# A change to a kernel

A Trainium2 kernel in raw Bass. Each change is traced through the code before it is run; then its result is given, and at the end why.

## The inputs

From the reference program:

~~~python
kernel_name = 'mk_conv_attn_hybrid_d2_conv_nhwc128_r2_4745e6'
~~~

The reference program's inputs, by name, type and shape:

~~~text
x: float32 [8, 32, 32, 64]
L0_conv_kernel: float32 [3, 3, 64, 64]
L0_conv_bias: float32 [64]
L0_conv_offset_w: float32 [3, 3, 64, 18]
L0_conv_offset_b: float32 [18]
L1_attn_Wq: float32 [64, 64]
L1_attn_bq: float32 [64]
L1_attn_Wk: float32 [64, 64]
L1_attn_bk: float32 [64]
L1_attn_Wv: float32 [64, 64]
L1_attn_bv: float32 [64]
L1_ffn_gate_w: float32 [32, 64]
L1_ffn_gate_b: float32 [32]
L1_ffn_weight1: float32 [32, 65, 256]
L1_ffn_weight2: float32 [32, 257, 64]
~~~

## The kernel

This version passes the check below. Parts that the changes do not touch are left out, as marked.

~~~python
from contextlib import ExitStack
import numpy as np
import concourse.bass as bass
from concourse import mybir
F32 = mybir.dt.float32
BF16 = mybir.dt.bfloat16
I32 = mybir.dt.int32
ALU = mybir.AluOpType
ACT = mybir.ActivationFunctionType
AX = mybir.AxisListType
B, H, W, C = 8, 32, 32, 64
T = H * W
P = 128
NT = T // P
BR = P // W
K = 3
NCH = NT + 1
HALO = 3
PR = 38
OCH = 2 * K * K
HB = 512
E, HID, TOP = 32, 256, 8
# ... lines 23 to 27 left out
NEG = -2.0 ** 43
ONE = 1
KINDS = 6
PW = BR * W
PIECES = T // PW
REACH = 5
# ... lines 34 to 49 left out
ACT_AT = dict(
# ... lines 51 to 54 left out
    rows=[-122, -118, -77, -72, -63, -59, -53, -48],
    half=[-50, 0],
# ... lines 57 to 87 left out
SP_AT = dict(
    second=[-160],
    tents=[-156],
# ... lines 91 to 94 left out
def constants():
    p = np.arange(P)
    r, w = p // W, p % W
    ident = np.eye(P)
    same = (p[:, None] // 2 == p[None, :] // 2) * 0.5
    diff = same * np.where(p[:, None] % 2 == 0, 1.0, -1.0)
    xbase = (w[:, None, None] + (np.arange(K) - 1)[None, :, None] - np.arange(W)[None, None, :]).reshape(P, -1)
    mask = np.where(p[None, :] > p[:, None], NEG, 0.0)
    half = np.full((P, NT), -0.5)
# ... lines 104 to 121 left out
def build(nc, dram, out):
    table, at = constants()
    x_blk = dram["x"].rearrange("b (t r) w c -> b (r w) t c", r=BR)
    near = nc.dram_tensor("near", (B, PIECES, K * K, KINDS * PW), F32, kind="Internal").ap()
    images = nc.dram_tensor("images", (B, C, T), F32, kind="Internal").ap()
    shifts = nc.dram_tensor("shifts", (B, P, 2 * P), F32, kind="Internal").ap()
    with ExitStack() as ctx:
        def sb(name, shape, dt=F32):
            return ctx.enter_context(nc.sbuf_tensor(name, shape, dt))
        def sem(name):
            return ctx.enter_context(nc.semaphore(name))
        const = sb("const", [P, table.shape[1]])
        def cst(name):
            return const[:, at[name][0]:at[name][1]]
# ... lines 136 to 140 left out
        s_past = sem("s_past")
        psum = ctx.enter_context(nc.psum_tensor("psum", [P, 8, HB], F32))
        ln2 = sb("ln2", [P, B, NT, C])
        logit_rows = sb("logits", [P, NG, T])
        logits = [logit_rows[:, g, :] for g in range(NG)]
        pm = sb("pm", [P, NG, T])
        with ExitStack() as conv:
# ... lines 148 to 151 left out
            img = csb("img", [P, 2, PR, W])
# ... lines 153 to 155 left out
            prep = Offsets(csb, csem, cst, psum, tok, img, flag, near, images, shifts, x_blk, s_past)
            convolve_and_attend(nc, dram, cst, const, at, psum, tok, x_blk, prep, near, images, shifts, img, flag, kern,
# ... lines 158 to 162 left out
        s_w = sem("s_w")
        lhs = sb("lhs", [C + 1, E, E])
        route(nc, dram, cst, psum, ln2, logits, pm, lhs, w1, w2, b2, pick, s_w, s_past)
        expert_out = sb("expert_out", [P, NG, GI, C])
        mlp(nc, cst, psum, w1, w2, b2, pick, s_w, lhs, expert_out)
        combine(nc, psum, tok, pm, expert_out, out)
class Offsets:
    def __init__(self, sb, sem, cst, psum, tok, img, flag, near, images, shifts, x_blk, s_past):
        self.cst, self.psum, self.tok, self.img, self.flag = cst, psum, tok, img, flag
        self.near, self.images, self.shifts, self.x_blk, self.s_past = near, images, shifts, x_blk, s_past
        self.ow_pair = sb("ow_pair", [P, K, 32])
        self.ow_last = sb("ow_last", [C, K, 32])
        self.ob = sb("ob", [P, 1])
        self.offT = sb("offT", [P, 2, P])
# ... lines 177 to 201 stand in the diff
        sync.wait_ge(self.s["off_sb"], b + 1)
        sync.dma_start(self.shifts[b].rearrange("p (h q) -> p h q", h=2), self.offT[:, :, :]).then_inc(self.s_shift[b % 2], 16)
# ... lines 204 to 213 stand in the diff
            ins = pe.transpose(self.psum[:, 0, q * P:(q + 1) * P],
                               self.tok[:, b, 2 * q:2 * q + 2, :].rearrange("p t c -> p (t c)"), self.cst("ident"))
        ins.then_inc(self.s["x_t"], 1)
    def keep_raw(self, eng, b, h):
        eng.wait_ge(self.s["x_t"], b + 1)
        if b >= 2:
# ... lines 220 to 231 stand in the diff
        dve.wait_ge(self.s["st"], 2 * b + 2)
# ... lines 233 to 268 stand in the diff
                pe.matmul(offP[32 * j:32 * j + 32, :].rearrange("m (h w) -> m h w", w=W)[:, :, a:z],
                          ow_pair[:, kx, :],
                          img[:, u, 8 * j + 2:8 * j + 10, a + kx - 1:z + kx - 1],
                          start=(n == 0), stop=False)
        for n, kx in enumerate((0, 2, 1)):
            a, z = max(0, 1 - kx), min(W, W + 1 - kx)
            for j in range(4):
                ins = pe.matmul(offP[32 * j:32 * j + 32, :].rearrange("m (h w) -> m h w", w=W)[:, :, a:z],
                                ow_last[:, kx, :],
                                img[0:C, u, 8 * j + 4:8 * j + 12, a + kx - 1:z + kx - 1],
                                start=False, stop=(n == K - 1))
        ins.then_inc(self.s["off_mm"], 1)
    def leave(self, act, b):
        act.wait_ge(self.s["off_mm"], b + 1)
        if b > 0:
            act.wait_ge(self.s["t_raw"], b)
            act.wait_ge(self.s_shift[(b - 1) % 2], 16 * ((b - 1) // 2 + 1))
            act.wait_ge(self.s["mx"], b)
        act.activation(self.offT[:, :, :], self.psum[:, 0, 0:2 * P].rearrange("p (h q) -> p h q", h=2), ACT.Identity,
                       bias=self.ob[:, 0:1]).then_inc(self.s["off_sb"], 1)
# ... lines 289 to 295 stand in the diff
                          kinds.unsqueeze(1).to_broadcast([P, 2, KINDS, PW]),
                          ALU.add).then_inc(self.s["t_raw"], 1)
        dve.tensor_reduce(self.mx[:, b:b + 1], self.offT[:, :, :], AX.XY, ALU.max,
                          apply_absolute_value=True).then_inc(self.s["mx"], 1)
    def tent(self, act, b, step):
        now = self.tents[:, :, PW:]
# ... lines 302 to 304 left out
        else:
            act.wait_ge(self.s["t_abs"], b + 1)
            act.activation(now, now, ACT.Relu, bias=1.0, scale=-1.0).then_inc(self.s["t_ok"], 1)
    def largest_of_all(self, dve):
        dve.wait_ge(self.s["mx"], B)
        dve.tensor_reduce(self.mx[:, B:B + 1], self.mx[:, 0:B], AX.X, ALU.max).then_inc(self.s["m1"], 1)
    def largest_in_row(self, pe):
        pe.wait_ge(self.s["m1"], 1)
        pe.transpose(self.psum[0:1, 0, 0:P], self.mx[:, B:B + 1], self.cst("ident")).then_inc(self.s["m2"], 1)
    def largest_shift(self, dve):
        dve.wait_ge(self.s["m2"], 1)
        dve.tensor_reduce(self.mrow[:, 0:1], self.psum[0:1, 0, 0:P].rearrange("p (j c) -> p j c", c=32)[:, :, 0:K * K],
                          AX.XY, ALU.max).then_inc(self.s["m3"], 1)
        dve.wait_ge(self.s["m3"], 1)
        dve.tensor_scalar(self.flag[:, :], self.mrow[:, 0:1], LIMIT, None, ALU.is_ge).then_inc(self.s["m4"], 1)
def convolve_and_attend(nc, dram, cst, const, at, psum, tok, x_blk, prep, near, images, shifts, img, flag, kern, kbias, wqk,
                        wv, bv, gate, ln2, logits, pm, s_past):
    ident, mask = cst("ident"), cst("mask")
    DEEP = 4
    XN = NT * K * K * W
    KX = K * W
    NG4 = B * PIECES
    STG, RING, ZRING = 3, 4, 3
    RROWS = RING * BR
    DIAG = (RROWS + 1) * W
    WN = K * REACH * RROWS * W
    with ExitStack() as ctx:
        def sb(name, shape, dt=F32):
            return ctx.enter_context(nc.sbuf_tensor(name, shape, dt))
        def sem(name):
            return ctx.enter_context(nc.semaphore(name))
        stage = sb("stage", [P, STG, K, KINDS, PW])
        wring = sb("wring", [P, WN + DIAG])
        zring = sb("zring", [P, ZRING, BR, K * C])
        conv_sb = sb("conv_sb", [P, HB])
        exact = sb("exact", [P, 2, 2, P], BF16)
        norm = Norm(sb, sem, cst, "an", s_past)
        norm2 = Norm(sb, sem, cst, "rn", s_past)
        ln = sb("ln", [P, 2, NT, C])
        channels = sb("channels", [P, T])
        lnT = channels[0:C + 1, :]
        rows4 = sb("rows4", [P, T // 4])
        qT = sb("qT", [P, T])
        kT = sb("kT", [P, T])
# ... lines 349 to 356 left out
        s = {n: sem("c_" + n) for n in names}
        s_const, s_rest, s_late = sem("s_const"), sem("s_rest"), sem("s_late")
        s_again = sem("c_again")
# ... lines 360 to 362 left out
        soon = (prep.ow_pair[:, :, :].rearrange("p a b -> p (a b)"), prep.ow_last[:, :, :].rearrange("p a b -> p (a b)"),
# ... lines 364 to 366 left out
        s_ones, s_exact = sem("c_ones"), sem("c_exact")
        f = {n: sem("f_" + n) for n in "both abs tx w_ok z_mm z_sb mm conv_ok xo".split()}
        s_stage = [sem(f"f_stage{n}") for n in range(STG)]
        flat_stage = stage.rearrange("p s k n q -> p (s k n q)")
        choice = Choice(sb, sem, "r0", logits[0], pm[:, 0, :], [flat_stage[:, n * T:(n + 1) * T] for n in range(3)])
# ... lines 372 to 418 left out
        def bank_free(pe, names, a, n, beside, lone=None):
# ... lines 420 to 423 left out
            if name == "turn":
                pe.wait_ge(prep.s["raw_lo"], b + 1)
                pe.wait_ge(prep.s["raw_hi"], b + 1)
            if name == "groups":
                pe.wait_ge(prep.s["gcp"], b + 1)
            if name == "offsets":
                pe.wait_ge(prep.s["off_sb"], b + 1)
            if name == "mix":
                pe.wait_ge(f["z_sb"], PIECES * b + i + 1)
            if name == "norm":
                pe.wait_ge(s["lnT"], ONE + b + 1)
# ... lines 435 to 447 left out
        def mix_piece(pe, m, bank, done):
            ks, cs = pieces[m]
            for n, c in enumerate(range(cs.start, cs.stop)):
                width = (ks.stop - ks.start) * K * C
                rhs = kp[:, 0:2, :] if ks.start == 0 else kp[:, 2, :]
                first = BR * c + ks.start
                ins = pe.matmul(psum[:, bank, n * width:(n + 1) * width],
                                img[:, 0, first:first + BR, :].rearrange("c r w -> c (r w)"), rhs,
                                start=True, stop=True)
            ins.then_inc(done, 1)
        def keep_piece(act, m, bank, done):
# ... lines 459 to 461 left out
            act.activation(mix[:, ks, cs, :], psum[:, bank, 0:n].rearrange("p (k c f) -> p k c f", **shape),
                           ACT.Copy).then_inc(done, 1)
# ... lines 464 to 469 left out
        def load_flag(eng):
            return eng.value_load(flag[0:1, 0:1], min_val=0, max_val=1)
        def image(a):
            return a if isinstance(a, int) else a - B
        def keep_logits(sync, a):
            g, r = divmod(a % B, GI)
            sync.wait_ge(s["lg_sb"], ONE + a + 1)
            for j in range(4):
                sync.dma_start(logits[g][E * r:E * r + E, j * (T // 4):(j + 1) * (T // 4)],
# ... lines 479 to 486 stand in the diff
                taps = near[b, p, K * kx:K * kx + K, :].rearrange("a n -> (a n)").unsqueeze(0)
                sync.dma_start(stage[W * kx:W * kx + W, q % STG].rearrange("p k n q -> p (k n q)"),
                               taps.to_broadcast([W, K * KINDS * PW])).then_inc(s_stage[q % STG], 16)
        def normed(a):
# ... lines 491 to 493 left out
        def pool_prepare(pool, b, n):
            if n in POOL_AT["normalise"]:
                prep.normalise(pool, b)
        def pool_attention(pool, a, n):
            if n in POOL_AT["centre"]:
                norm.centre(pool, tok[:, image(a)], a, s["ln"])
            if n in POOL_AT["norm"]:
# ... lines 501 to 503 left out
                pool.tensor_tensor(tok[:, image(a)], tok[:, image(a)], bv[:, :].unsqueeze(1).to_broadcast([P, NT, C]),
# ... lines 505 to 512 left out
        def column_tents(act, q, step):
            dx = stage[0:KX, q % STG, :, 0, :]
            if step == 0:
                act.wait_ge(s_stage[q % STG], K * 16 * (q // STG + 1))
                act.activation(dx, dx, ACT.Abs, bias=cst("negx")[0:KX, 0:1]).then_inc(f["abs"], 1)
            else:
                act.wait_ge(f["abs"], q + 1)
                act.activation(dx, dx, ACT.Relu, bias=1.0, scale=-1.0).then_inc(f["tx"], 1)
        def keep_rows(act, q):
# ... lines 522 to 524 left out
            act.activation(zring[0:KX, q % ZRING].rearrange("p (s e) f -> p e s f", e=2),
                           psum[0:KX, 0:2, 0:2 * K * C].rearrange("p e (s f) -> p e s f", s=2),
                           ACT.Copy).then_inc(f["z_sb"], 1)
        def conv_leave(act, b, half):
            act.wait_ge(f["mm"], 2 * PIECES * b + (10 if half == 0 else 2 * PIECES))
            if b > 0:
                act.wait_ge(f["xo"], b)
            rows = slice(C * half, C * half + C)
            act.activation(conv_sb[rows, :], psum[rows, 2 + half, :], ACT.Identity,
                           bias=kbias[rows, 0:1]).then_inc(f["conv_ok"], 1)
        def conv_sum(dve, b, half):
            rows, others = slice(C * half, C * half + C), slice(C - C * half, P - C * half)
            dve.wait_ge(f["conv_ok"], 2 * b + half + 1)
            dve.tensor_tensor(conv_sb[rows, :], psum[others, 2 + half, :], conv_sb[rows, :], ALU.add).then_inc(f["both"], 1)
        def act_leave(act, a, n):
# ... lines 540 to 543 left out
            act.activation(pT[:, t % DEEP, j * P:(j + nb) * P], psum[:, prob_bank(n, a), 0:nb * P],
                           ACT.Copy).then_inc(s["pe"], 1)
        def keep_channels(act, done):
            blocks = lnT[0:C, :].rearrange("c (q h p) -> c q h p", h=2, p=P)
            for h in range(2):
                ins = act.activation(blocks[:, :, h, :], psum[C * h:C * h + C, 4, :].rearrange("c (q p) -> c q p", p=P),
                                     ACT.Copy)
            ins.then_inc(done, 1)
        def act_prepare(act, b, n):
            if n in ACT_AT["raw"]:
                prep.keep_raw(act, b, 0)
            if n in ACT_AT["leave"]:
                prep.leave(act, b)
            if n in ACT_AT["tent"]:
                prep.tent(act, b, ACT_AT["tent"].index(n))
        def act_convolve(act, b, n):
# ... lines 560 to 563 left out
            if n in ACT_AT["rows"]:
                keep_rows(act, PIECES * b + ACT_AT["rows"].index(n))
            if n in ACT_AT["half"]:
                conv_leave(act, b, ACT_AT["half"].index(n))
        def act_attention(act, a, n):
            if n in ACT_AT["norm"]:
                act.wait_ge(s["xt"], ONE + a + 1)
                act.wait_ge(s["qk"], ONE + a)
                keep_channels(act, s["lnT"])
            if n in ACT_AT["query"]:
                act.wait_ge(s["qk"], ONE + a + 1)
                for h in range(2):
                    act.activation(qT[C * h:C * h + C, :], wide(0, a)[0:C, :], ACT.Copy, scale=scale).then_inc(s["q_sb"], 1)
            if n in ACT_AT["prob"]:
                act_leave(act, a, ACT_AT["prob"].index(n))
            if n in ACT_AT["exp"]:
                t = ACT_AT["exp"].index(n)
                act.wait_ge(s["mx"], ONE + a * NT + t + 1)
# ... lines 582 to 585 left out
                act.activation(prob[:, t % 2, 0:(t + 1) * P].rearrange("p (h k) -> p h k", k=row_half(t)),
                               score_rows(t, a), ACT.Exp,
                               bias=negmax[:, t:t + 1], accum_out=rsum[:, 0, t:t + 1]).then_inc(s["ex"], 1)
# ... lines 589 to 591 left out
            if n in ACT_AT["logits"]:
                act.wait_ge(s["lg"], ONE + a + 1)
                act.wait_ge(s["lg_ok"], ONE + 64 * a)
                act.activation(rows4[:, :], psum[:, 4, 0:T // 4], ACT.Copy).then_inc(s["lg_sb"], 1)
            if n in ACT_AT["out"]:
                act.wait_ge(s["pv"], ONE + (a + 1) * (NT // 2))
                act.wait_ge(s["ot"], ONE + a)
                act.activation(oT[:, :], psum[:, 7, :], ACT.Copy).then_inc(s["oT"], 1)
        def dve_prepare(dve, b, n):
            if n in DVE_AT["raw"]:
                prep.keep_raw(dve, b, 1)
            if n in DVE_AT["statistics"]:
# ... lines 604 to 609 stand in the diff
                    prep.largest_of_all(dve)
        def dve_convolve(dve, b, n):
            if n in DVE_AT["weights"]:
                g, ky = divmod(DVE_AT["weights"].index(n), K)
                weights(dve, PIECES * b + g, ky)
            if n in DVE_AT["sum"]:
                conv_sum(dve, b, DVE_AT["sum"].index(n))
            if n in DVE_AT["tokens"]:
                dve.wait_ge(f["xo"], b + 1)
                add_halves(dve, b, s["x1"])
                if b == B - 1:
                    prep.largest_shift(dve)
        def dve_attention(dve, a, n):
# ... lines 623 to 638 left out
            if n in DVE_AT["max"]:
                t = DVE_AT["max"].index(n)
                dve.wait_ge(s["sc"], ONE + 2 * (a * NT + t + 1))
                dve.tensor_reduce(negmax[:, t:t + 1], score_rows(t, a), AX.XY, ALU.max,
                                  negate=True).then_inc(s["mx"], 1)
# ... lines 644 to 646 left out
            if n in DVE_AT["weigh"]:
                dve.wait_ge(s["ot"], ONE + a + 1)
                dve.wait_ge(s["rs"], ONE + a + 1)
                for h in range(2):
                    dve.tensor_tensor(att[:, h::2, :], psum[:, 7 - h, 0:NT // 2 * C].rearrange("p (t f) -> p t f", f=C),
                                      rsum[:, 1, h::2].unsqueeze(2).to_broadcast([P, NT // 2, C]),
                                      ALU.mult).then_inc(s["at"], 1)
# ... lines 654 to 669 left out
        def weights(dve, q, ky):
            rows = wring[0:KX, 0:WN].rearrange("p (k d r) -> p k d r", k=K, d=REACH)
            place = slice(q % RING * PW, (q % RING + 1) * PW)
# ... lines 673 to 676 left out
            dve.tensor_tensor(rows[:, ky, :, place], stage[0:KX, q % STG, ky, 1:, :],
                              stage[0:KX, q % STG, ky, 0, :].unsqueeze(1).to_broadcast([KX, REACH, PW]),
                              ALU.mult).then_inc(f["w_ok"], 1)
        def pe_score(pe, a, t):
# ... lines 681 to 686 stand in the diff
            parts = 2 if t > 2 else 1
            n = half // parts
            for c in range(parts):
                for h in ((1,) if t == 0 else (1, 0)):
                    bank = score_bank(t, a) + (0 if t == 0 else h)
                    first = (0 if t == 0 else h * half) + c * n
# ... lines 693 to 696 left out
            for h in range(2):
                ins = pe.matmul(psum[:, score_bank(t, a) + (0 if t == 0 else 1), half - P:half], exact[C:P, h, 0, :],
                                exact[C:P, h, 1, :], start=False, stop=(h == 1))
            ins.then_inc(s["sc"], 1 if t > 0 else 2)
        def pe_turn_prob(pe, a, n):
            t, j, nb = chunks[n]
            pe.wait_ge(s["ex"], ONE + a * NT + t + 1)
            for m in range(nb):
                ins = pe.transpose(psum[:, prob_bank(n, a), m * P:(m + 1) * P],
                                   prob[:, t % 2, (j + m) * P:(j + m + 1) * P], ident)
# ... lines 707 to 718 left out
        def to_channels(pe, src, done):
            for q in range(NT // 2):
                ins = pe.transpose(psum[:, 4, q * P:(q + 1) * P],
                                   src[:, 2 * q:2 * q + 2, :].rearrange("p t c -> p (t c)"), ident)
            ins.then_inc(done, 1)
        def pe_prepare(pe, b, n):
            if n in PE_AT["turn"]:
                bank_free(pe, in_z, b, n, True)
                prep.to_channels(pe, b)
            if n in PE_AT["groups"]:
                bank_free(pe, in_z, b, n, True)
                prep.group_sums(pe, b)
            if n in PE_AT["offsets"]:
                bank_free(pe, in_z, b, n, True)
                if b == 0:
                    pe.wait_ge(s_rest, 16 * (1 + len(soon)))
                    pe.wait_ge(s_late, 16 * len(late))
                prep.offsets(pe, b)
        def pe_convolve(pe, b, n, touched):
# ... lines 738 to 740 left out
            if n in PE_AT["pair"]:
                i = PE_AT["pair"].index(n)
                conv_pair(pe, b, i, touched)
                if b == B - 1 and i == 2 * PIECES - 1:
                    pe.wait_ge(f["z_sb"], NG4)
                    prep.largest_in_row(pe)
            if n in PE_AT["back"]:
                conv_back(pe, b)
        def pe_attention(pe, a, n, beside=True):
            if n in PE_AT["norm"]:
                pe.wait_ge(s["ln"], ONE + a + 1)
                bank_free(pe, in_s, a, n, beside)
                pe.sem_inc(s_past, 1)
# ... lines 754 to 759 stand in the diff
                                    start=True, stop=True)
                ins.then_inc(s["qk"], 1)
            if n in PE_AT["score"]:
                t = PE_AT["score"].index(n)
# ... lines 764 to 778 left out
            if n in PE_AT["gate"]:
                pe.wait_ge(s["lnT2"], ONE + a + 1)
                bank_free(pe, in_s, a, n, beside)
                for j in range(4):
                    ins = pe.matmul(psum[E * j:E * j + E, 4, 0:T // 4], gate[:, :], lnT[:, j * (T // 4):(j + 1) * (T // 4)],
# ... lines 784 to 794 left out
        def mix_rows(pe, q):
            b, g = divmod(q, PIECES)
            for n in range(2):
                for kx in range(K):
                    for e in range(2):
                        row = HALO - e + BR * g + 2 * n + e
                        ins = pe.matmul(psum[W * kx:W * kx + W, e, n * K * C:(n + 1) * K * C],
                                        img[C * e:C * e + C, b % 2, row, :], kern[C * e:C * e + C, kx, :],
                                        start=True, stop=True)
            ins.then_inc(f["z_mm"], 1)
        def row_products(i, touched):
            found = []
            for ky in range(K):
                for half in range(2):
                    for e in range(2):
                        y = 2 * i + e
                        first = y - ky - 1
                        lo, hi = max(first, 16 * half), min(first + REACH, 16 * half + 16)
# ... lines 813 to 844 left out
        def fast_path_over(eng):
            eng.wait_ge(s["lg_ok"], ONE + 64 * B)
            eng.wait_ge(s["ln2"], ONE + B)
            eng.wait_ge(choice.s_tk, 1)
        def sync_again(sync):
# ... lines 850 to 854 left out
            for b in range(B):
                sync.wait_ge(s["g_x1"], ONE + b)
                sync.dma_start(prep.rows(0), images[b].rearrange("c (h w) -> c h w", w=W)).then_inc(s["g_img"], 16)
                sync.dma_start(img[C:P, 0, HALO - 1:HALO - 1 + H, :],
                               images[b].rearrange("c (h w) -> c h w", w=W)).then_inc(s["g_img"], 16)
                sync.dma_start(prep.offT[:, :, :], shifts[b].rearrange("p (h q) -> p h q", h=2)).then_inc(s["g_img"], 16)
# ... lines 861 to 876 left out
        def act_again(act):
            fast_path_over(act)
            with act.Fori(0, B) as b:
# ... lines 880 to 882 left out
                act.activation(slow_x, slow_x, ACT.Relu, bias=1.0, scale=-1.0).then_inc(s["g_tent"], 1)
# ... lines 884 to 888 left out
                with act.Fori(0, NT // 2) as jt:
                    for h in range(2):
# ... lines 891 to 894 left out
                        act.activation(gy, gy, ACT.Relu, bias=1.0, scale=-1.0).then_inc(s["g_y"], 1)
                        for k in range(K):
                            for c in range(NCH):
# ... lines 898 to 900 left out
                                act.activation(gT[:, c, :, :].rearrange("p x q -> p (x q)"),
                                               psum[:, 0, 0:K * P], ACT.Copy).then_inc(s["g_ev"], 1)
                        act.wait_ge(s["g_mm"], ONE + (bt + 1) * K)
                        act.activation(conv_sb[C * h:C * h + C, bass.ds(jt * P, P)], psum[0:C, 2, 0:P],
                                       ACT.Identity, bias=kbias[0:C, 0:1]).then_inc(s["g_conv"], 1)
# ... lines 906 to 909 left out
        def dve_again(dve):
            fast_path_over(dve)
            dve.wait_ge(s_again, 16 * (B + 1))
            with dve.Fori(0, B) as b:
# ... lines 914 to 921 left out
                with dve.Fori(0, NT) as t:
# ... lines 923 to 930 left out
                    for k in range(K):
                        for c in range(NCH):
                            dve.wait_ge(s["g_tp"], ONE + bt * K * NCH + (k * NCH + c))
                            dve.tensor_tensor(
# ... lines 935 to 937 left out
                                .to_broadcast([P, K, BR, W]), ALU.mult).then_inc(s["g_w"], 1)
# ... lines 939 to 948 left out
        def pe_again(pe):
            fast_path_over(pe)
            with pe.Fori(0, B) as b:
# ... lines 952 to 982 left out
                for q in range(4):
                    ins = pe.transpose(psum[:, 3, q * P:(q + 1) * P], conv_sb[:, q * P:(q + 1) * P], ident)
# ... lines 985 to 989 left out
        def unless_near(eng, again):
            eng.wait_ge(prep.s["m4"], 1)
            large = load_flag(eng)
            with eng.If(large < 1):
                eng.nop()
            with eng.Else():
                again(eng)
        touched = [set() for _ in range(B)]
        with nc.Block() as block:
            @block.sync
            def _(sync):
                for b in range(2):
                    prep.load(sync, b)
                for name, dst in zip(late_names, late):
                    sync.dma_start(dst, dram[name]).then_inc(s_late, 16)
                for b in range(2, B):
                    prep.load(sync, b)
                for x in starts[0::3]:
                    sync.sem_inc(x, ONE)
                for turn in turns(SP_AT):
                    for n in range(STEPS):
                        for b, at in images_at(SP_AT, turn, n):
                            if at in SP_AT["second"]:
                                prep.second_half(sync, b)
                            if at in SP_AT["tents"]:
                                prep.keep_tents(sync, b)
# ... lines 1016 to 1019 left out
                for n in range(2):
                    sync.wait_ge(prep.s_img[n], 16 * (B // 2))
                    sync.wait_ge(prep.s_shift[n], 16 * (B // 2))
                sync.wait_ge(s["lg_ok"], ONE + 64 * B)
                unless_near(sync, sync_again)
            @block.gpsimd
# ... lines 1026 to 1035 stand in the diff
                        for b, at in images_at(POOL_AT, turn, n):
                            pool_prepare(pool, b, at)
                            pool_attention(pool, b, at)
                unless_near(pool, pool_again)
            @block.scalar
            def _(act):
                act.dma_start(const[:, 0:early], dram["const"][:, 0:early]).then_inc(s_const, 16)
                act.dma_start(const[:, early:], dram["const"][:, early:]).then_inc(s_rest, 16)
# ... lines 1044 to 1049 stand in the diff
                            act_prepare(act, b, at)
                            act_convolve(act, b, at)
                            act_attention(act, b, at)
                            if b == B - 1 and at == ACT_CHOICE:
                                choice.exponentials(act)
                unless_near(act, act_again)
            @block.vector
            def _(dve):
# ... lines 1058 to 1067 stand in the diff
                            dve_prepare(dve, b, at)
                            dve_convolve(dve, b, at)
                            dve_attention(dve, b, at)
                            if b == B - 1 and at in DVE_CHOICE:
                                dve_choice(dve, DVE_CHOICE.index(at))
                unless_near(dve, dve_again)
# ... lines 1074 to 1081 stand in the diff
                            pe_prepare(pe, b, at)
                            pe_convolve(pe, b, at, touched[b])
                            pe_attention(pe, b, at)
                unless_near(pe, pe_again)
class Norm:
    def __init__(self, sb, sem, cst, tag, s_past):
        self.tmp = sb(tag + "_tmp", [P, 2, NT, C])
        self.small = sb(tag + "_small", [P, 3, NT])
        self.half = cst("half")
        self.s_past = s_past
        (self.s_sum, self.s_mean, self.s_xc, self.s_sq, self.s_var, self.s_eps,
         self.s_rstd) = (sem(f"{tag}_{n}") for n in ("sum", "mean", "xc", "sq", "var", "eps", "rstd"))
    def sums(self, dve, src, b):
        small = self.small
        dve.tensor_reduce(small[:, 0, :], src, AX.X, ALU.add).then_inc(self.s_sum, 1)
        dve.wait_ge(self.s_sum, b + 1)
        dve.tensor_scalar(small[:, 0, :], small[:, 0, :], -1.0 / C, None, ALU.mult).then_inc(self.s_mean, 1)
# ... lines 1099 to 1102 left out
    def centre(self, pool, src, b, done):
# ... lines 1104 to 1107 left out
        pool.tensor_tensor(xc, src, small[:, 0, :].unsqueeze(2).to_broadcast([P, NT, C]), ALU.add).then_inc(self.s_xc, 1)
        pool.wait_ge(self.s_xc, b + 1)
        pool.tensor_tensor(sq, xc, xc, ALU.mult).then_inc(self.s_sq, 1)
    def finish(self, pool, dst, b, done, free, uses):
# ... lines 1112 to 1114 left out
        pool.tensor_scalar(small[:, 2, :], small[:, 1, :], 1.0 / C, LN_EPS, ALU.mult, ALU.add).then_inc(self.s_eps, 1)
        pool.wait_ge(self.s_eps, b + 1)
        pool.tensor_tensor(small[:, 2, :], small[:, 2, :], self.half, ALU.pow).then_inc(self.s_rstd, 1)
        pool.wait_ge(self.s_rstd, b + 1)
        pool.wait_ge(free, uses)
        pool.tensor_tensor(dst, xc, small[:, 2, :].unsqueeze(2).to_broadcast([P, NT, C]), ALU.mult).then_inc(done, 1)
class Choice:
    def __init__(self, sb, sem, tag, logits, pm, work):
# ... lines 1123 to 1126 left out
        (self.s_mx, self.s_ex, self.s_rc, self.s_pr, self.s_top, self.s_rep,
         self.s_tk) = (sem(f"{tag}_{n}") for n in ("mx", "ex", "rc", "pr", "top", "rep", "tk"))
    def largest(self, dve):
        dve.tensor_reduce(self.nmx[:, :], self.logits, AX.X, ALU.max, negate=True).then_inc(self.s_mx, 1)
    def exponentials(self, act, run=0):
        act.wait_ge(self.s_mx, run + 1)
        act.activation(self.ex, self.logits, ACT.Exp, bias=self.nmx[:, 0:1],
                       accum_out=self.tsum[:, 0:1]).then_inc(self.s_ex, 1)
    def probabilities(self, dve, run=0):
# ... lines 1136 to 1138 left out
        dve.tensor_scalar(self.pr, self.ex, self.tsum[:, 1:2], None, ALU.mult).then_inc(self.s_pr, 1)
# ... lines 1140 to 1145 left out
    def keep(self, dve, run=0):
        dve.wait_ge(self.s_rep, run + 1)
        dve.scalar_tensor_tensor(self.pm, self.left, 0.0, self.pr, ALU.is_lt, ALU.mult).then_inc(self.s_tk, 1)
def route(nc, dram, cst, psum, ln2, logits, pm, lhs, w1, w2, b2, pick, s_w, s_past):
    ident = cst("ident")
    with ExitStack() as ctx:
        def sb(name, shape, dt=F32):
            return ctx.enter_context(nc.sbuf_tensor(name, shape, dt))
        def sem(name):
            return ctx.enter_context(nc.semaphore(name))
        work = sb("work", [P, 3, T])
        choice = Choice(sb, sem, "r1", logits[1], pm[:, 1, :], [work[:, n, :] for n in range(3)])
        takenT = sb("takenT", [P, NG, NT, P])
        s = {n: sem("r_" + n) for n in "pad tt tT po pT".split()}
        with nc.Block() as block:
# ... lines 1161 to 1181 left out
            def _(act):
                choice.exponentials(act)
                act.wait_ge(s["pad"], 2)
                for g in range(NG):
                    act.wait_ge(s["tt"], g + 1)
                    act.activation(takenT[:, g].rearrange("p a q -> p (a q)"),
                                   psum[:, 2 * g:2 * g + 2, :].rearrange("p a q -> p (a q)"),
                                   ACT.Copy).then_inc(s["tT"], 1)
                    act.wait_ge(s["po"], g + 1)
                    for h in range(2):
                        act.activation(lhs[0:C, :, g * GI + h:(g + 1) * GI:2].rearrange("c e q -> c q e"),
                                       psum[C * h:C * h + C, 4 + g, 0:GI // 2 * E]
                                       .rearrange("c (q e) -> c q e", e=E), ACT.Copy).then_inc(s["pT"], 1)
# ... lines 1195 to 1213 left out
def mlp(nc, cst, psum, w1, w2, b2, pick, s_w, lhs, expert_out):
    ident = cst("ident")
    QN = P // E
    NI = E // QN
    with ExitStack() as ctx:
        def sb(name, shape, dt=F32):
            return ctx.enter_context(nc.sbuf_tensor(name, shape, dt))
        def sem(name):
            return ctx.enter_context(nc.semaphore(name))
# ... lines 1223 to 1225 left out
        s = {n: sem("e_" + n) for n in "h gelu t hT o out moved zero kept".split()}
        layer1 = psum[:, 0:4, :].rearrange("p a q -> p (a q)").rearrange("p (i q) -> p i q", i=NI)
        with nc.Block() as block:
# ... lines 1229 to 1267 left out
            def _(dve):
# ... lines 1269 to 1277 left out
                for u in range(GI):
                    rows = slice(E * u, E * u + E)
                    dve.tensor_copy(expert_out[rows, :, u, :],
                                    psum[rows, 1, 0:NG * C].rearrange("p (g f) -> p g f", g=NG)).then_inc(s["kept"], 1)
# ... lines 1282 to 1285 left out
def combine(nc, psum, tok, pm, expert_out, out):
    pieces = [(g, h) for g in range(NG) for h in range(NT // 2)]
    out_tok = out.rearrange("b (t r) w c -> (r w) b t c", r=BR)
    with ExitStack() as ctx:
        def sem(name):
            return ctx.enter_context(nc.semaphore(name))
        s = {n: sem("f_" + n) for n in "y x st_sync st_act".split()}
        def store(eng, odd, done):
            for n, (g, h) in enumerate(pieces):
                images, t = slice(g * GI, (g + 1) * GI), 2 * h + odd
                eng.wait_ge(s["x"], n + 1)
                eng.dma_start(out_tok[:, images, t, :], tok[:, images, t, :]).then_inc(done, 16)
            eng.wait_ge(done, 16 * len(pieces))
# ... lines 1299 to 1324 left out
    for k, half in ((0, 0), (1, C), (2, 0)):
# ... lines 1326 to 1370 left out
~~~

## The check

Each version is built for the chip and then run in the instruction-level simulator with its race detector on. The run must end, and the outputs must be finite and agree with the reference within bounds. A version can fail by a data race, a semaphore race, a deadlock, NaN or inf, wrong values, a read of memory that it has not written, or a refusal by the build. The simulator fills memory that was never written with NaN and refuses most reads of bytes that still belong to an earlier tile.

## Change 1, to the kernel above

~~~diff
--- before.py
+++ after.py
@@ -177,25 +177,28 @@
         self.tents = sb("tents", [P, 2, KINDS * PW])
         self.st = sb("st", [C, 2, 6])
         self.mv = sb("mv", [C, 2])
-        self.gs = sb("gs", [C, 8])
+        self.gs = sb("gs", [P, 8])
         self.mx = sb("mx", [P, B + 1])
         self.mrow = sb("mrow", [1, 2])
         self.s_x = [sem(f"s_x{n}") for n in range(3)]
         self.s_up = [sem(f"s_up{n}") for n in range(2)]
         self.s_img = [sem(f"s_img{n}") for n in range(2)]
         self.s_shift = [sem(f"s_shift{n}") for n in range(2)]
-        self.s_near = sem("s_near")
+        self.s_near = [sem(f"s_near{n}") for n in range(4)]
         self.s = {n: sem("p_" + n) for n in ("pad0 x_t raw_lo raw_hi st mv grp gcp vv rs1 rstd nmr pn off_mm off_sb t_raw t_abs "
-                                             "t_ok mx m1 m2 m3 m4").split()}
+                                             "t_ok mx m1 m2 m3 m4 twin up0").split()}
     def rows(self, b):
         return self.img[0:C, b % 2, HALO:HALO + H, :]
-    def half_rows(self, b, h):
-        return self.rows(b).rearrange("c (q h r) w -> c q h (r w)", h=2, r=BR)[:, :, h, :]
+    def twin(self, b):
+        return self.img[C:P, b % 2, HALO - 1:HALO - 1 + H, :]
+    def half_rows(self, rows, h):
+        return rows.rearrange("c (q h r) w -> c q h (r w)", h=2, r=BR)[:, :, h, :]
     def load(self, sync, b):
         sync.dma_start(self.tok[:, b, :, :], self.x_blk[b]).then_inc(self.s_x[min(b, 2)], 16)
     def second_half(self, sync, b):
         sync.wait_ge(self.s["pn"], b + 1)
-        sync.dma_start(self.img[C:P, b % 2, HALO - 1:HALO - 1 + H, :], self.rows(b)).then_inc(self.s_up[b % 2], 16)
+        if b > 0:
+            sync.dma_start(self.twin(b), self.rows(b)).then_inc(self.s_up[b % 2], 16)
         sync.dma_start(self.images[b].rearrange("c (h w) -> c h w", w=W), self.rows(b)).then_inc(self.s_img[b % 2], 16)
     def keep_tents(self, sync, b):
         to = self.near[b]
@@ -204,10 +207,10 @@
         sync.wait_ge(self.s["t_ok"], b + 1)
         for j in range(4):
             place = to[2 * j:2 * j + 2].rearrange("h a n -> a h n")
-            sync.dma_start(place[:, :, PW:], self.tents[32 * j:32 * j + K * K, :, PW:]).then_inc(self.s_near, 16)
-            sync.dma_start(place[:, :, 0:PW], self.tents[32 * j + K * K:32 * j + OCH, :, 0:PW]).then_inc(self.s_near, 16)
-    def tents_kept(self, eng, b):
-        eng.wait_ge(self.s_near, 16 * 8 * (b + 1))
+            sync.dma_start(place[:, :, PW:], self.tents[32 * j:32 * j + K * K, :, PW:]).then_inc(self.s_near[j], 16)
+            sync.dma_start(place[:, :, 0:PW], self.tents[32 * j + K * K:32 * j + OCH, :, 0:PW]).then_inc(self.s_near[j], 16)
+    def tents_kept(self, eng, b, j):
+        eng.wait_ge(self.s_near[j], 16 * 2 * (b + 1))
     def to_channels(self, pe, b):
         pe.wait_ge(self.s_x[min(b, 2)], 16 if b < 2 else 16 * (B - 2))
         for q in range(NT // 2):
@@ -220,12 +223,22 @@
             eng.wait_ge(self.s_img[b % 2], 16 * (b // 2))
         src = self.psum[C * h:C * h + C, 0, :].rearrange("c (q n) -> c q n", n=P)
         if h == 0:
-            eng.activation(self.half_rows(b, h), src, ACT.Copy).then_inc(self.s["raw_lo"], 1)
+            ins = eng.activation(self.half_rows(self.rows(b), h), src, ACT.Copy)
         else:
-            eng.tensor_copy(self.half_rows(b, h), src).then_inc(self.s["raw_hi"], 1)
+            ins = eng.tensor_copy(self.half_rows(self.rows(b), h), src)
+        if b == 0:
+            ins.then_inc(self.s["twin"], 1)
+            if h == 0:
+                ins = eng.activation(self.half_rows(self.twin(b), h), src, ACT.Copy)
+            else:
+                ins = eng.tensor_copy(self.half_rows(self.twin(b), h), src)
+        ins.then_inc(self.s["raw_lo" if h == 0 else "raw_hi"], 1)
     def statistics(self, dve, b):
-        dve.wait_ge(self.s["raw_lo"], b + 1)
-        dve.wait_ge(self.s["raw_hi"], b + 1)
+        if b == 0:
+            dve.wait_ge(self.s["twin"], 2)
+        else:
+            dve.wait_ge(self.s["raw_lo"], b + 1)
+            dve.wait_ge(self.s["raw_hi"], b + 1)
         for n in range(2):
             dve.bn_stats(self.st[:, n, :], self.rows(b)[:, 16 * n:16 * n + 16, :].rearrange("c h w -> c (h w)")
                          ).then_inc(self.s["st"], 1)
@@ -233,36 +246,52 @@
         if b > 0:
             dve.wait_ge(self.s["grp"], b)
         dve.bn_aggr(self.mv[:, :], self.st[:, :, :]).then_inc(self.s["mv"], 1)
-    def group_place(self, b):
-        return self.psum[0:C, 0, 0:3]
+    def group_rows(self, b):
+        return slice(0, P if b == 0 else C)
     def group_sums(self, pe, b):
-        grp = self.group_place(b)
         pe.wait_ge(self.s["mv"], b + 1)
-        pe.matmul(grp[:, 0:2], self.cst("same")[0:C, 0:C], self.mv[:, :], start=True, stop=True)
-        pe.matmul(grp[:, 2:3], self.cst("diff")[0:C, 0:C], self.mv[:, 0:1], start=True, stop=True).then_inc(self.s["grp"], 1)
+        for c in range(0, self.group_rows(b).stop, C):
+            grp = self.psum[c:c + C, 0, 0:3]
+            pe.matmul(grp[:, 0:2], self.cst("same")[0:C, 0:C], self.mv[:, :], start=True, stop=True)
+            ins = pe.matmul(grp[:, 2:3], self.cst("diff")[0:C, 0:C], self.mv[:, 0:1], start=True, stop=True)
+        ins.then_inc(self.s["grp"], 1)
     def scales(self, dve, b):
-        gs = self.gs
+        gs = self.gs[self.group_rows(b), :]
         dve.wait_ge(self.s["grp"], b + 1)
         if b > 0:
             dve.wait_ge(self.s["pn"], b)
-        dve.tensor_copy(gs[:, 0:3], self.group_place(b)).then_inc(self.s["gcp"], 1)
+        dve.tensor_copy(gs[:, 0:3], self.psum[self.group_rows(b), 0, 0:3]).then_inc(self.s["gcp"], 1)
         dve.wait_ge(self.s["gcp"], b + 1)
         dve.scalar_tensor_tensor(gs[:, 3:4], gs[:, 2:3], gs[:, 2:3], gs[:, 1:2],
                                  ALU.mult, ALU.add).then_inc(self.s["vv"], 1)
     def normalise(self, pool, b):
-        gs = self.gs
+        gs = self.gs[self.group_rows(b), :]
         pool.wait_ge(self.s["vv"], b + 1)
         pool.sem_inc(self.s_past, 1)
         pool.tensor_scalar(gs[:, 3:4], gs[:, 3:4], GN_EPS, None, ALU.add).then_inc(self.s["rs1"], 1)
         pool.wait_ge(self.s["rs1"], b + 1)
-        pool.tensor_tensor(gs[:, 4:5], gs[:, 3:4], self.cst("half")[0:C, 0:1], ALU.pow).then_inc(self.s["rstd"], 1)
-        pool.wait_ge(self.s["rstd"], b + 1)
-        pool.tensor_scalar(self.rows(b), self.rows(b), gs[:, 0:1], gs[:, 4:5], ALU.subtract, ALU.mult).then_inc(self.s["pn"], 1)
+        pool.tensor_tensor(gs[:, 4:5], gs[:, 3:4], self.cst("half")[self.group_rows(b), 0:1], ALU.pow).then_inc(self.s["rstd"], 1)
+        if b > 0:
+            pool.wait_ge(self.s["rstd"], b + 1)
+            pool.tensor_scalar(self.rows(b), self.rows(b), gs[:, 0:1], gs[:, 4:5],
+                               ALU.subtract, ALU.mult).then_inc(self.s["pn"], 1)
+    def normalise_first(self, dve):
+        gs = self.gs
+        dve.wait_ge(self.s["raw_lo"], 1)
+        dve.wait_ge(self.s["raw_hi"], 1)
+        dve.wait_ge(self.s["rstd"], 1)
+        dve.tensor_scalar(self.rows(0), self.rows(0), gs[0:C, 0:1], gs[0:C, 4:5],
+                          ALU.subtract, ALU.mult).then_inc(self.s["pn"], 1)
+        dve.tensor_scalar(self.twin(0), self.twin(0), gs[C:P, 0:1], gs[C:P, 4:5],
+                          ALU.subtract, ALU.mult).then_inc(self.s["up0"], 1)
     def offsets(self, pe, b):
         img, ow_pair, ow_last = self.img, self.ow_pair, self.ow_last
         u, offP = b % 2, self.psum[:, 0, 0:2 * P]
         pe.wait_ge(self.s["pn"], b + 1)
-        pe.wait_ge(self.s_up[u], 16 * (b // 2 + 1))
+        if b == 0:
+            pe.wait_ge(self.s["up0"], 1)
+        else:
+            pe.wait_ge(self.s_up[u], 16 * (b // 2 + u))
         for n, kx in enumerate((1, 0, 2)):
             a, z = max(0, 1 - kx), min(W, W + 1 - kx)
             for j in range(4):
@@ -289,7 +318,8 @@
     def distances(self, dve, b):
         kinds = self.cst("kinds").rearrange("p (k n) -> p k n", k=KINDS)
         if b > 0:
-            self.tents_kept(dve, b - 1)
+            for j in range(4):
+                self.tents_kept(dve, b - 1, j)
         dve.wait_ge(self.s["off_sb"], b + 1)
         dve.tensor_tensor(self.tents[:, :, :].rearrange("p h (k n) -> p h k n", k=KINDS),
                           self.offT[:, :, :].unsqueeze(2).to_broadcast([P, 2, KINDS, PW]),
@@ -479,8 +509,8 @@
                                rows4[E * j:E * j + E, :]).then_inc(s["lg_ok"], 16)
         def load_piece(sync, q):
             b, p = divmod(q, PIECES)
-            if p == 0:
-                prep.tents_kept(sync, b)
+            if p % 2 == 0:
+                prep.tents_kept(sync, b, p // 2)
             if q >= STG:
                 sync.wait_ge(f["w_ok"], K * (q - STG + 1))
             for kx in range(K):
@@ -604,6 +634,12 @@
                 prep.statistics(dve, b)
             if n in DVE_AT["scales"]:
                 prep.scales(dve, b)
+                if b == 0:
+                    dve.wait_ge(s_rest, 16 * (1 + len(soon)))
+                    for h in range(2):
+                        dve.tensor_copy(exact[C:P, h, 0, :], ident[C * h:C * h + C, :]).then_inc(s_exact, 1)
+                        dve.tensor_copy(exact[C:P, h, 1, :], mask[C * h:C * h + C, :]).then_inc(s_exact, 1)
+                    prep.normalise_first(dve)
             if n in DVE_AT["distances"]:
                 prep.distances(dve, b)
                 if b == B - 1:
@@ -681,6 +717,7 @@
             if t == 0:
                 pe.wait_ge(s["q_sb"], ONE + 2 * (a + 1))
                 pe.wait_ge(s["k_sb"], ONE + 2 * (a + 1))
+                pe.wait_ge(s_exact, 4)
             if t == 1 and alone(a):
                 pe.wait_ge(prep.s["m3"], 1)
             half = row_half(t)
@@ -754,6 +791,7 @@
                 to_channels(pe, normed(a), s["xt"])
             if n in PE_AT["project"]:
                 pe.wait_ge(s["lnT"], ONE + a + 1)
+                pe.wait_ge(s_ones, 1)
                 bank_free(pe, in_s, a, n, beside)
                 for h in range(2):
                     ins = pe.matmul(psum[:, 4 + h, :], wqk[:, :], lnT[:, h * HB:(h + 1) * HB],
@@ -1026,10 +1064,8 @@
             def _(pool):
                 pool.memset(img[:, :, :, :], 0.0).then_inc(prep.s["pad0"], 1)
                 pool.wait_ge(prep.s["pad0"], 1)
-                pool.memset(lnT[C:C + 1, :], 1.0).then_inc(s_ones, 1)
                 for x in starts[1::3]:
                     pool.sem_inc(x, ONE)
-                pool.wait_ge(s_ones, 1)
                 pool.wait_ge(s_const, 16)
                 for turn in turns(POOL_AT):
                     for n in range(STEPS):
@@ -1044,6 +1080,8 @@
                 for name, dst in zip(soon_names, soon):
                     act.dma_start(dst, dram[name]).then_inc(s_rest, 16)
                 act.wait_ge(prep.s["pad0"], 1)
+                act.activation(lnT[C:C + 1, :], img[C:C + 1, :, :, :].rearrange("c u h w -> c (u h w)")[:, 0:T], ACT.Identity,
+                               bias=1.0).then_inc(s_ones, 1)
                 for turn in turns(ACT_AT):
                     for n in range(STEPS):
                         for b, at in images_at(ACT_AT, turn, n):
@@ -1058,10 +1096,6 @@
                 for x in starts[2::3]:
                     dve.sem_inc(x, ONE)
                 dve.wait_ge(prep.s["pad0"], 1)
-                dve.wait_ge(s_rest, 16 * (1 + len(soon)))
-                for h in range(2):
-                    dve.tensor_copy(exact[C:P, h, 0, :], ident[C * h:C * h + C, :]).then_inc(s_exact, 1)
-                    dve.tensor_copy(exact[C:P, h, 1, :], mask[C * h:C * h + C, :]).then_inc(s_exact, 1)
                 for turn in turns(DVE_AT):
                     for n in range(STEPS):
                         for b, at in images_at(DVE_AT, turn, n):
@@ -1074,8 +1108,6 @@
             @block.tensor
             def _(pe):
                 pe.wait_ge(s_const, 16)
-                pe.wait_ge(s_exact, 4)
-                pe.wait_ge(s_ones, 1)
                 for turn in turns(PE_AT):
                     for n in range(STEPS):
                         for b, at in images_at(PE_AT, turn, n):
~~~

### Trace

1. Hunks in order.
- `gs` becomes [P, 8]. `s_near` becomes four semaphores. `twin` and `up0` are added.
- `half_rows` takes rows, and `twin(b)` is img[64:128, b%2, 2:34].
- `second_half` skips the twin DMA for b = 0. `tents_kept` takes j.
- `keep_raw` at b = 0 writes rows(0) and twin(0) from PSUM bank 0. `statistics(0)` waits `twin` ≥ 2.
- `group_sums(0)` writes partitions 0-63 and 64-127 of bank 0. `scales` and `normalise` at b = 0 span 128 partitions. `normalise_first` runs on the Vector engine and increments `pn` and `up0`.
- `offsets` changes its twin wait. `distances` and `load_piece` use the four semaphores.
- The `exact` copies move into `dve_prepare` at scales(0), and `s_exact` is waited in `pe_score`.
- The ones row of `lnT` moves from a Pool memset to an ACT activation reading `img`. `s_ones` is waited at project. The starting PE waits on `s_exact` and `s_ones` go.

2. Do the split `s_near` counts fit? `keep_tents` issues two DMAs per j per image, so image 0 brings each semaphore to 32 and image 7 to 256. `eng.wait_ge(self.s_near[j], 16 * 2 * (b + 1))` asks exactly that. Piece p reads near[b, p]. DMA group j writes places 2j and 2j+1. The waits fall at p = 0, 2, 4, 6 with j = 0, 1, 2, 3, and odd p follows its even neighbour on the same queue. Could image b+1's increments meet image b's wait? `distances(b+1)` waits all four for image b before it rewrites `tents`, so no later DMA starts early.

3. Does the twin DMA count hold? s_up[0] now gets increments for b = 2, 4, 6 and s_up[1] for 1, 3, 5, 7. `16 * (b // 2 + u)` gives b=1: 16, b=2: 16, b=3: 32, b=6: 48, b=7: 64. All agree. b = 0 waits `up0` ≥ 1, set by the second Vector operation of `normalise_first`.

4. Is `pn` raced by two engines? Vector gives the first increment and Pool gives those for b ≥ 1. Pool's `normalise(1)` waits `vv` ≥ 2, which follows `scales(1)`, which waits `pn` ≥ 1. The order is closed.

5. Does the Vector wait on `rstd` deadlock? Vector issues `vv` for image 0, waits `s_rest` (ACT's DMAs), then waits `rstd` ≥ 1. Pool's `normalise(0)` needs only `vv` ≥ 1, `pad0`, `s_const` and Pool's own `rs1` ≥ 1. No printed line makes Pool wait on later Vector work, though the step tables are left out.

6. Groups over 128 partitions. For c = 0 and 64 the outputs are psum[0:64] and psum[64:128], K = 64, M = 64, N = 2 and 1. Each matmul is single with start=True. The Trainium skill's PSUM page says the clear touches bits, not data, so column 2's clear leaves columns 0-1. One increment on the last matmul suffices, since matmuls complete in program order. Does ACT still read bank 0 for its twin copy when PE writes the groups? `mv` no longer implies that copy has ended, but `bank_free` for groups runs first, and its "turn" branch waits `raw_lo` and `raw_hi`, now incremented after the twin copies. Which earlier use it selects is in left-out lines. The pointer scalars and inputs of `normalise_first` share start partitions (0 with 0, 64 with 64). `cst("half")[0:128, 0:1]` exists on all partitions.

7. `exact`: four copies, four increments, and PE waits 4 at t = 0 before its use in `pe_score`. The removed PE wait also implied `s_rest`; `offsets(0)` waits `s_rest` itself. `ident`, `same` and `diff` are used earlier under `s_const`; whether they lie inside `early` is left out.

8. The ones row. ACT runs `act.activation(lnT[C:C + 1, :], img[C:C + 1, :, :, :].rearrange("c u h w -> c (u h w)")[:, 0:T], ACT.Identity, bias=1.0)` after `pad0`. It yields 0 + 1 = 1, provided the source is still zero. The source is partition 64, u = 0, elements 0-1023, which is image rows 0 to 31 (one u holds 38·32 = 1216 elements). Who else writes those bytes? `twin(0)` is partitions 64-127, u = 0, rows 2 to 33, which includes partition 64. Half h = 0 is written by ACT itself. Half h = 1 is written by Vector: `ins = eng.tensor_copy(self.half_rows(self.twin(b), h), src)`. With r = 4 and h = 1 that covers image rows 6-9, 14-17, 22-25 and 30-33. Rows 6-9, 14-17, 22-25 and 30-31 overlap ACT's read.

9. Does anything order ACT's read before Vector's write? Vector's waits up to there are `pad0` ≥ 1 (Pool) and `eng.wait_ge(self.s["x_t"], b + 1)`; the `s_img` wait is under b ≥ 2. `x_t` comes from PE's transposes, which wait `s_const` and `s_x[0]`. `s_const` is raised by a DMA that ACT started before the activation, so it says nothing of the activation. `s_x[0]` comes from a sync DMA. The old `pe.wait_ge(s_ones, 1)` at PE's start would have carried ACT → PE → `x_t` → Vector, but this diff removes it; the new one stands at "project", long after. Vector's first wait on ACT's work is `twin` ≥ 2 in `statistics(0)`, after its own twin copy in queue order. That copy is issued in `keep_raw(dve, 0, 1)`, since its first half must raise `twin` before statistics can pass.

10. Could queue order help? ACT and Vector are separate instruction streams synchronised only by semaphores, per the Trainium skill's architecture page. In time the activation probably ends first, because the image load, transposes and a first Vector copy take longer. That makes values likely right, but it is timing, not an order.

11. Remaining: `project` waits `s_ones` ≥ 1 before lnT row 64 is read, and `keep_channels` writes only rows 0-63. These are sound.

12. Weighing. The counts, the deadlock question and the operand rules come out clean on the printed lines. The fault found is the ACT read of img partition 64, rows 0-31, against Vector's twin(0) write, with no semaphore path between them. A race detector should report it near the start of the run, before any output is compared. The forecast is a data race; the main doubt is a left-out wait in `bank_free` for the first turn.

Verdict before the run: it fails with a data race (chance of passing: 12 in 100).

### Result

The version failed with a data race.

~~~text
RaceCondition: Single-core race (core 0)
WRITE(img) without proper synchronization with prior op READ(img) which is Activation instruction #6, but this WRITE is only synchronized with Activation instructions through #0.
Prior Instruction I-1045 : ACT Activation wait:S[p_pad0]>=1 out=[dt.float32@channels_set+65536:[[1024, 1], [1, 1024]]] in=[dt.float32@img_set+155648:[[2432, 1], [1, 1024]], 1, 1, 0] func=ActivationFunctionType.Identity  update:S[c_ones]++1
Current Instruction I-2735 : DVE TensorCopy out=[dt.float32@img_set+155840:[[2432, 64], [256, 4], [1, 128]]] in=[dt.float32@psum_set+262144:[[4096, 64], [1, 512]]]  update:S[p_raw_hi]++1
~~~

## Trying a fix

Steps 8 and 9 found it: I-1045 is the `lnT` activation that raises `c_ones`, and I-2735 is Vector's `twin(0)` copy that raises `p_raw_hi`. The zeros can come from partition 64 of `u = 1`, which `twin(0)` never touches and which is first overwritten after `raw_lo` reaches 2.

~~~diff
--- before.py
+++ after.py
@@ -1081,5 +1081,5 @@
                     act.dma_start(dst, dram[name]).then_inc(s_rest, 16)
                 act.wait_ge(prep.s["pad0"], 1)
-                act.activation(lnT[C:C + 1, :], img[C:C + 1, :, :, :].rearrange("c u h w -> c (u h w)")[:, 0:T], ACT.Identity,
+                act.activation(lnT[C:C + 1, :], img[C:C + 1, 1, :, :].rearrange("c h w -> c (h w)")[:, 0:T], ACT.Identity,
                                bias=1.0).then_inc(s_ones, 1)
                 for turn in turns(ACT_AT):
~~~

The next writer of partition 64 at `u = 1` is the DMA of `second_half(1)`. It waits `pn` ≥ 2, which goes back through `vv`, `grp` and `mv` to `raw_lo` ≥ 2, raised by a later ACT instruction. The 1216 zeros there cover T = 1024, and no count changes. The remaining risk is a second fault in the moved waits, where left-out lines decide; a pass is likely. Chance of passing: 83 in 100.

The patched version passed the check.

The pass confirms that the race is gone; the patched version was not run on a chip. The patch cures the fault: `twin(0)` writes only `u = 0`, so the two accesses no longer meet, and no wait is added. It takes back no part of the change. A Vector wait on `s_ones` before its `twin(0)` copy would also order the pair (not run). No run tested the other hunks alone.

## Why change 1 failed

Two engines that touch the same bytes, one of them writing, need a semaphore path between them, and the Trainium skill's architecture page says engines synchronise only through semaphores. Before the change none was needed here: a Pool memset wrote the ones row and read no `img`.

A chip is exposed too: a late read would put image data plus 1 in part of the ones row. No printed line bounds how late that read can come (not run).

The trace in hindsight. Steps 8 and 9 decided it, and the message bears out the rows that step 8 names. The guess in step 10 that the activation probably ends first rests on no measured time.

The doubt left in step 12, a hidden wait in `bank_free`, is settled: none orders the pair. Steps 5, 6 and 7 leaned on left-out lines (the step tables, the earlier use that `bank_free` selects, the extent of `early`). The patched version keeps those parts and passed, so the check found no fault there.

To carry over. When a change adds a read of another buffer, list every writer of the exact bytes read, and check that a semaphore path, allowing for any wait the change removes, orders the read against each writer on another engine, and a wait or an explicit drain orders it against each writer on the same engine.
